# A change to a kernel

A Trainium2 kernel in raw Bass. Each change is traced through the code before it is run; then its result is given, and at the end why.

## The inputs

From the reference program:

~~~python
kernel_name = 'mk_recurrent_d1_jaxref_r4_9cc255'
~~~

The reference program's inputs, by name, type and shape:

~~~text
L0_attn_u: float32 [8, 1024, 256]
L0_attn_D: float32 [256]
L0_attn_Lambda_re: float32 [64]
L0_attn_Lambda_im: float32 [64]
L0_attn_log_dt: float32 [256]
L0_attn_W_re: float32 [256, 64]
L0_attn_W_im: float32 [256, 64]
L0_ffn_w_gate: float32 [704, 256]
L0_ffn_w_up: float32 [704, 256]
L0_ffn_w_down: float32 [256, 704]
~~~

## The kernel

This version passes the check below. Parts that the changes do not touch are left out, as marked.

~~~python
from contextlib import ExitStack
import numpy as np
import concourse.bass as bass
from concourse import mybir
F32 = mybir.dt.float32
F16 = mybir.dt.float16
BF16 = mybir.dt.bfloat16
U32 = mybir.dt.uint32
I32 = mybir.dt.int32
ALU = mybir.AluOpType
ACT = mybir.ActivationFunctionType
AX_X = mybir.AxisListType.X
AX_XY = mybir.AxisListType.XY
RMAX = bass.bass_isa.ReduceOp.max
P = 128
SEQS, LSEQ, H = 8, 1024, 256
NT = SEQS * LSEQ // P
NP = NT // 2
# ... lines 19 to 21 left out
I = 704
BLK = 16
NB = I // BLK
XB = H // BLK
KT = H // P
NC = 2 * (NB + XB)
# ... lines 28 to 35 stand in the diff
SHRINK = 1.0 + 2.0 ** -22
XS = 2.0 ** 11
CS = 2.0 ** 8
MAGIC = 1.5 * 2.0 ** 23
SQ = 0.15625 * 2.0 ** 22
# ... lines 41 to 47 stand in the diff
    def mark(self, ins):
        ins.then_inc(self.sem, 1)
        self.n = self.n + 1
        return ins
    def settle(self, upto=None):
        self.eng.wait_ge(self.sem, self.n if upto is None else upto)
def after(eng, sem, value):
    if not isinstance(value, int) or value > 0:
        eng.wait_ge(sem, value)
def build(nc, u, u_rev, D, Lre, Lim, logdt, Wre, Wim, wg, wu, wd, out):
    kpad = nc.dram_tensor("kpad", (H, 2, 3 * P), F16)
    u_t = u.rearrange("s l h -> (s l) h").rearrange("(t p) h -> p t h", p=P)
    urev = u_rev.rearrange("t p h -> p t h")
    out_t = out.rearrange("s l h -> (s l) h").rearrange("(t p) h -> p t h", p=P)
    with ExitStack() as ctx:
        ctx.enter_context(nc.allow_non_contiguous_dma(reason="a small load of D"))
        def sb(name, shape, dt):
# ... lines 65 to 71 stand in the diff
        wdl = sb("wdl", [P, RT, H], F16)
        id16 = sb("id16", [P, P], F16)
        rstd = sb("rstd", [P, NT], F32)
        nmr = sb("nmr", [P, NT], F32)
        con = sb("con", [P, 8], F32)
        work = sb("work", [P, 14336], F32)
        sm = sb("sm", [P, 864], F32)
# ... lines 79 to 83 left out
        hilo = [carve(2 * I).bitcast(F16).rearrange("p (t c) -> p t c", t=2) for _ in range(2)]
        sg = carve(I)
        hT = [carve(I).bitcast(F16).rearrange("p (c t) -> p c t", c=NC11) for _ in range(2)]
        tpl_words = [carve(4 * 2 * P) for _ in range(2)]
        tpl = [words.bitcast(F16).rearrange("p (r c) -> p r c", c=2 * P) for words in tpl_words]
        LATE = used[0]
        vb = [carve(NC * BLK) for _ in range(2)]
        rbuf = carve(NC * BLK // 2)
        xhl_xT = work[:, used[0]:used[0] + 8 * H]
        xhl_words = carve(4 * H)
        xhl = [xhl_words[:, 2 * H * i:2 * H * (i + 1)].bitcast(F16).rearrange("p (t c) -> p t c", t=2) for i in range(2)]
        xT_words = carve(4 * H)
        xT = [xT_words[:, 2 * H * i:2 * H * (i + 1)].bitcast(F16).rearrange("p (t c k) -> p t c k", t=2, c=4) for i in range(2)]
        xin = [v[:, 2 * I:].rearrange("p (t h) -> p t h", t=2) for v in vb]
        by_blk = [v.rearrange("p (c k) -> p c k", k=BLK) for v in vb]
        d_bf, r_f16 = (rbuf.bitcast(dt).rearrange("p (c k) -> p c k", k=BLK) for dt in (BF16, F16))
# ... lines 100 to 104 left out
        HB, XH = slice(0, 2 * NB), slice(2 * NB, NC)
        bm, s_, rs, fl = (small(NC) for _ in range(4))
        b6 = rs
        shi = small(NC).bitcast(BF16).rearrange("p (c i) -> p c i", i=JI)
        slo = small(NC).bitcast(F16).rearrange("p (c i) -> p c i", i=JI)
# ... lines 110 to 116 stand in the diff
        p_hT2 = ps[:, 0:I].bitcast(F16).rearrange("p (c t) -> p c t", c=NC11)
# ... lines 118 to 129 stand in the diff
        s_wn = sem("s_wn")
        s_d = sem("s_d")
# ... lines 132 to 177 left out
        nm_ok = sem("nm_ok")
        fl_ok = sem("fl_ok")
# ... lines 180 to 186 stand in the diff
        x_r = sem("x_r")
        x_hl = sem("x_hl")
        x_tp = sem("x_tp")
        x_tc = sem("x_tc")
# ... lines 191 to 193 left out
        gu_p = sem("gu_p")
        sg_a = sem("sg_a")
        h_v = sem("h_v")
        v_v = sem("v_v")
        sq_a = sem("sq_a")
        p2_v = sem("p2_v")
# ... lines 200 to 202 left out
        hl_v = sem("hl_v")
        hT_p = sem("hT_p")
# ... lines 205 to 213 stand in the diff
        WW = 2 * RW + 2 * I
        scr, late = [0], [LATE - 1024]
# ... lines 216 to 233 left out
        stt = early[:, 1792:1792 + NT * 6]
        kt = lasting(256)
        kh = lasting(128).bitcast(F16)
        kl = lasting(128).bitcast(F16)
# ... lines 238 to 240 left out
        rn_r = lasting(2 * NT)
# ... lines 242 to 244 left out
        mean, va, sq0, rq = (early[:, 1792 + NT * (6 + i):1792 + NT * (7 + i)] for i in range(4))
        xflat = xh[:, :, :, :, :].rearrange("p q a t c -> p (q a t c)").bitcast(F32)
# ... lines 247 to 268 left out
        def part_of(cols, out, part, width, scale):
            q = r_f16[:, cols, :].rearrange("p (t b) k -> p t (b k)", b=width // BLK)
            o = out[:, :, part * width:(part + 1) * width]
            sc = scale[:, cols, :].rearrange("p c (o i) -> p c o i", o=1)
            return q, o, sc.to_broadcast([P, cols.stop - cols.start, JO, JI])
        def columns(x, ch):
            return slice(0 if ch else 2 * NB, NC if x else 2 * NB)
        def pieces(x, ch):
            c = columns(x, ch)
            if not ch:
                return [c]
            middle = NC // 2 if x else NB
            return [slice(0, middle), slice(middle, c.stop)]
        def pieces_before(it):
            return 2 * it + 1 if not isinstance(it, int) or it > 0 else it + 2
        C_GATE, C_FLOOR, C_DOWN, C_CONV, C_ROUND = range(5)
        w_out = []
        for n in range(8):
            mat, part, k = n // 4, n // 2 % 2, n % 2
            w_out.append((ps[:, 512 * n:512 * n + I // 2].bitcast(F16), wgu[:, part, k, mat * I:mat * I + I]))
        for n in range(5):
            dst, c0, chunks = (wdh, 4 * n, NC11) if n < 3 else (wdl, 4 * (n - 3), RT)
            c = min(4, chunks - c0)
            w_out.append((ps[:, 512 * n:512 * n + 128 * c].bitcast(F16).rearrange("p (c h) -> p c h", h=H),
                          dst[:, c0:c0 + c, :]))
        block = ctx.enter_context(nc.Block())
        NF = NT // 4
# ... lines 296 to 301 stand in the diff
                after(sp, x_r, p - 1)
                sp.dma_start(xin[1 - par], u_t[:, bass.ds(p * 2, 2), :]).then_inc(x_in[par], 16)
            sp.dma_start(dt, bass.AP(logdt.tensor, logdt.offset, [[0, P], [1, H]])).then_inc(s_small, 16)
            for m, w in enumerate((Lre, Lim)):
                dst = (lre, lim)[m]
                for half in range(2):
                    sp.dma_start(dst[64 * half:64 * half + 64, :], w.rearrange("(n o) -> n o", o=1)).then_inc(s_small, 16)
            for m, w in enumerate((Wre, Wim)):
                for half in range(2):
                    sp.dma_start(wn[:, m, :, 64 * half:64 * half + 64],
                                 w.rearrange("(t p) n -> p t n", p=P)).then_inc(s_wn, 16)
            sp.wait_ge(s_const, 2)
            sp.dma_start(dk[0:16, :], D.rearrange("(o g) -> o g", g=16)).then_inc(s_d, 16)
            for m, w in enumerate((wg, wu)):
                base = wraw[:, m * RW:(m + 1) * RW].rearrange("p (t k) -> p t k", k=H)
                sp.dma_start(base[:, 0:RT - 1, :], w[0:(RT - 1) * P, :].rearrange("(t p) k -> p t k", p=P)).then_inc(s_w, 16)
                sp.dma_start(base[0:I - (RT - 1) * P, RT - 1, :], w[(RT - 1) * P:I, :]).then_inc(s_w, 16)
            sp.dma_start(wraw[:, 2 * RW:].rearrange("p (t i) -> p t i", t=2),
                         wd.rearrange("(t p) i -> p t i", p=P)).then_inc(s_w, 16)
            for i in range(4):
                sp.dma_start(gbuf[:, 16 * i:16 * i + 16, :], urev[:, 16 * i:16 * i + 16, :]).then_inc(s_xa[i], 16)
            for p in range(2):
                load_x(p, p)
            sp.wait_ge(k_zero, 1)
            for lo in (0, 2 * P - 1):
                w = P - 1 if lo == 0 else P
                sp.dma_start(kpad.ap()[:, :, lo:lo + w].rearrange("(p a) b i -> p (a b) i", p=P),
                             zero.bitcast(F16).rearrange("p (r i) -> p r i", i=P)[:, :, 0:w]).then_inc(k_pad, 16)
            load_x(2, 0)
            def store_filter():
                sp.wait_ge(k_split, 2)
                for part, src in enumerate((kh, kl)):
                    for a in range(8):
                        sp.dma_start(
                            bass.AP(kpad, part * 3 * P + P - 1 + 16 * a, [[16 * 6 * P, 16], [6 * P, 16], [1, 16]]),
                            src[16 * a:16 * a + 16, :].rearrange("p (g b) -> p g b", b=16)).then_inc(k_dram, 16)
            def load_t(n, par):
# ... lines 339 to 356 stand in the diff
            sp.wait_ge(w_ca, 6)
            load_t(0, 0)
            sp.wait_ge(x_hl, 2 * S_CONV + 4)
            load_t(1, 1)
            with sp.Fori(0, (S_OUT - S_CONV) // 2 - 1) as q:
                for par in range(2):
                    load_x(q * 2 + (S_CONV + par + 3), 1 - par)
                    for k in range(4):
                        load_t(q * 8 + (4 * par + k + 2), k % 2)
            for it in (S_OUT - 2, S_OUT - 1):
# ... lines 367 to 388 stand in the diff
            nc.gpsimd.memset(dk, 0.0).then_inc(s_const, 1)
            for t in (id16[:], id32):
# ... lines 391 to 400 left out
            def tables(it, x, ch):
                cols = columns(x, ch)
                pool.wait_ge(b6_v, it + 1)
# ... lines 404 to 409 stand in the diff
                if ch:
                    own.settle()
                    own.mark(nc.gpsimd.tensor_scalar(ti.bitcast(I32), ei.bitcast(I32), -EXP1, (254 + 11) * EXP1,
                                                     ALU.mult, ALU.add))
                    own.settle()
                    own.mark(nc.gpsimd.tensor_tensor(
                        s_[:, HB].rearrange("p (t b) -> p t b", t=2), b6[:, HB].rearrange("p (t b) -> p t b", t=2),
                        ti.rearrange("p (t o) -> p t o", o=1).to_broadcast([P, 2, NB]), ALU.mult))
                own.settle()
                s2 = s_[:, cols].rearrange("p (c i) -> p c i", i=1).to_broadcast([P, cols.stop - cols.start, JI])
                own.mark(nc.gpsimd.tensor_copy(shi[:, cols, :], s2))
                own.settle()
                nc.gpsimd.tensor_tensor(slo[:, cols, :], s2, shi[:, cols, :], ALU.subtract).then_inc(tb_p, 1)
                if ch:
                    after(pool, gs_a, it - 1)
# ... lines 425 to 444 stand in the diff
                nc.gpsimd.tensor_tensor(q, q, sc, ALU.mult).then_inc(w_v, 1)
            pool.wait_ge(w_max, 1)
# ... lines 447 to 449 left out
            for m in range(2):
                rows = uu[:, 16 + 8 * m:24 + 8 * m, :]
                own.mark(nc.gpsimd.tensor_tensor(rows, rows, wt[:, m, :].rearrange("p (o h) -> p o h", o=1)
                                                 .to_broadcast([P, 8, H]), ALU.mult))
            own.settle()
            nc.gpsimd.tensor_tensor(uu[:, 16:24, :], uu[:, 16:24, :], uu[:, 24:32, :], ALU.add).then_inc(k_aw, 1)
            for n, cols in enumerate((slice(0, RW), slice(2 * RW, WW))):
                pool.wait_ge(w_e, n + 1)
                own.mark(nc.gpsimd.tensor_tensor(wraw[:, cols], we[n], wraw[:, cols], ALU.subtract))
                own.settle()
                nc.gpsimd.tensor_tensor(wraw[:, cols], we[n], wraw[:, cols], ALU.subtract).then_inc(w_rp, 1)
# ... lines 461 to 464 left out
            q, sc = by_block(w_dn, 2 * nbk, WW // BLK)
            nc.gpsimd.tensor_tensor(q, q, sc, ALU.mult).then_inc(w_d, 1)
# ... lines 467 to 473 stand in the diff
                    pool.wait_ge(x_hl, 2 * (it + 3))
# ... lines 475 to 496 stand in the diff
                for t in range(4):
                    tile = gbuf[:, bass.ds(g * 4 + t, 1), :].rearrange("p o h -> p (o h)")
                    ins = nc.scalar.activation(tile, tile, ACT.Identity, scale=rs_c[:, bass.ds(g * 4 + t, 1)],
                                               bias=nm_c[:, bass.ds(g * 4 + t, 1)])
                ins.then_inc(a_xs, 1)
# ... lines 502 to 508 stand in the diff
                    tile = xin[1 - par][:, t, :]
                    ins = nc.scalar.activation(tile, tile, ACT.Identity, scale=rstd[:, bass.ds(p * 2 + t, 1)],
                                               bias=nmr[:, bass.ds(p * 2 + t, 1)])
                ins.then_inc(x_n, 1)
            def x_copy(p, par):
                act.wait_ge(x_tp, p + 1)
                after(act, gu_p, p * 2 - 2)
                nc.scalar.copy(xT[par], p_xT).then_inc(x_tc, 1)
            def h_copy(n, par, src=p_hT):
                act.wait_ge(hT_p, n + 1)
                after(act, dn_p, n - 1)
                nc.scalar.copy(hT[par], src).then_inc(hT_a, 1)
            def silu_gate(m):
                act.wait_ge(gu_p, m + 1)
                after(act, h_v, m)
                nc.scalar.activation(sg, p_gu[:, 0:I], ACT.Silu, scale=con[:, C_GATE:C_GATE + 1]).then_inc(sg_a, 1)
            def silu_out(n, t, par, src=None):
                act.wait_ge(dn_p, n + 1)
# ... lines 527 to 578 stand in the diff
            nc.scalar.activation(dt, dt, ACT.Exp).then_inc(k_exp, 1)
            nc.scalar.activation(lre, lre, ACT.Exp).then_inc(k_exp, 1)
            act.wait_ge(k_log, 1)
            for r in range(8):
                ins = nc.scalar.activation(uu[:, 24 + r, :], ang, ACT.Identity, scale=float(16 * r), bias=phi[:, 2:3])
            ins.then_inc(k_row4, 1)
# ... lines 585 to 588 left out
            for i in range(4):
                act.wait_ge(k_ang, i + 1)
                nc.scalar.activation(uu[:, 8 * i:8 * i + 8, :], uu[:, 8 * i:8 * i + 8, :], ACT.Sin, scale=-6.2831845
                                     ).then_inc(k_sin, 1)
            rows = [(r, r) for r in range(16)] + [(16 + r, 16 * r) for r in range(8)]
            for r, m in rows:
                nc.scalar.activation(kk[:, r, :], lgm, ACT.Exp, scale=float(m)).then_inc(k_sin, 1)
            act.wait_ge(w_v, 2)
            for d, cols in zip(w_d16, W_COLS):
                nc.scalar.activation(d, wraw[:, cols], ACT.Square, scale=float(SQ ** 0.5)).then_inc(w_sq, 1)
            act.wait_ge(w_sq, 3)
            for n, d in enumerate((w_d16[0], w_d16[2])):
# ... lines 601 to 605 left out
                a_scale(2 * n + 1)
            act.wait_ge(ln_ok, 1)
# ... lines 608 to 614 stand in the diff
            act.wait_ge(w_d, 1)
            for k in range(2):
# ... lines 617 to 622 left out
            act.wait_ge(k_pad, 32)
            x_norm(1, 1)
# ... lines 625 to 638 stand in the diff
            act.wait_ge(con_ok, 1)
            with act.Fori(0, (S_OUT - S_CONV) // 2) as q:
                for par in range(2):
                    step(q * 2 + (S_CONV + par), par, True, True, True, True, True, True, cv=True)
            with act.Fori(0, (NP - 4 - S_OUT) // 2) as q:
                for par in range(2):
                    step(q * 2 + (S_OUT + par), par, True, True, True, True, True, True)
            step(NP - 4, 0, True, True, True, True, True, True)
            step(NP - 3, 1, True, True, False, True, True, True)
# ... lines 648 to 653 stand in the diff
                silu_out(NT - 2 + t, t, 1, (None, p_dn2)[t])
        @block.vector
# ... lines 656 to 665 stand in the diff
                    dve.wait_ge(x_n, it + 3)
                if ch:
                    dve.wait_ge(h_v, it * 2)
                own.mark(V.tensor_reduce(bm[:, cols], by_blk[pp][:, cols], AX_X, ALU.max,
                                         apply_absolute_value=True))
                own.settle()
                own.mark(V.scalar_tensor_tensor(s_[:, cols], bm[:, cols], SHRINK / 6.0, fl[:, cols], ALU.mult, ALU.max))
                own.settle()
                own.mark(V.reciprocal(rs[:, cols], s_[:, cols]))
            def scales_and_largest(it, pp, x, ch):
                cols = columns(x, ch)
                if x:
                    dve.wait_ge(x_n, it + 3)
                if ch:
                    dve.wait_ge(h_v, it * 2)
# ... lines 681 to 687 stand in the diff
                    V.tensor_reduce(mt, b6[:, HB].rearrange("p (t b) -> p t b", t=2), AX_X, ALU.max).then_inc(b6_v, 1)
                else:
                    ins.then_inc(b6_v, 1)
                    dve.wait_ge(b6_v, it + 1)
                own.mark(V.reciprocal(rs_p[:, cols], b6[:, cols]))
            def inverse(pp, x, ch, rs=rs):
                own.settle()
                for c in pieces(x, ch):
                    v = by_blk[pp][:, c]
                    sc = rs[:, c].rearrange("p (c k) -> p c k", k=1).to_broadcast([P, c.stop - c.start, BLK])
                    V.tensor_tensor(v, v, sc, ALU.mult).then_inc(v_v, 1)
            def h_largest(it):
                own.settle()
                after(dve, gs_a, it - 1)
                own.mark(V.tensor_reduce(mt, s_[:, HB].rearrange("p (t b) -> p t b", t=2), AX_X, ALU.max))
                own.settle()
                V.tensor_scalar(p2.bitcast(U32), mt.bitcast(U32), EXPONENT, None, ALU.bitwise_and).then_inc(p2_v, 1)
            def h_normalise(it):
                dve.wait_ge(p2_v, it)
# ... lines 707 to 710 left out
            def twice(cols):
                return s_[:, cols].rearrange("p (c i) -> p c i", i=1).to_broadcast([P, cols.stop - cols.start, JI])
            def scale_hi(cols):
                own.settle()
                own.mark(V.tensor_scalar(shi[:, cols, :], twice(cols), XS, None, ALU.mult))
                own.settle()
            def scale_lo(cols):
                own.mark(V.scalar_tensor_tensor(slo[:, cols, :], twice(cols), XS, shi[:, cols, :], ALU.mult, ALU.subtract))
            def round_a(it, pp, n, c):
                dve.wait_ge(sq_a, pieces_before(it) + (n + 1))
                v = by_blk[pp][:, c]
                own.mark(V.scalar_tensor_tensor(v, d_bf[:, c], C0, v, ALU.add, ALU.subtract))
# ... lines 723 to 725 left out
            def x_parts(p, par):
                dve.wait_ge(x_r, p + 1)
                after(dve, x_tp, p - 1)
                for part, scale in enumerate((shi, slo)):
                    q, o, sc = part_of(XH, xhl[par], part, H, scale)
                    V.tensor_tensor(o, q, sc, ALU.mult).then_inc(x_hl, 1)
# ... lines 732 to 743 left out
            def h_parts(p, par, only=(0, 1)):
                own.settle()
                after(dve, hT_p, p * 2 - 2)
                t0, t1 = only[0], only[-1] + 1
                for part, scale in enumerate((shi, slo)):
                    q, o, sc = part_of(slice(NB * t0, NB * t1), hilo[par][:, t0:t1], part, I, scale)
                    ins = V.tensor_tensor(o, q, sc, ALU.mult)
                    own.mark(ins) if part == 0 else ins.then_inc(hl_v, 1)
# ... lines 752 to 754 left out
            V.memset(wraw[64:128, 2 * RW - H:2 * RW], 0.0).then_inc(s_const, 1)
# ... lines 756 to 763 left out
            V.tensor_scalar(ang, dt, lim, float(1.0 / (2.0 * np.pi)), ALU.mult, ALU.mult).then_inc(k_log, 1)
            dve.wait_ge(k_log, 1)
            rows = [(r, r, 0) for r in range(16)] + [(16 + r, 16 * r, 1) for r in range(8)]
            for n, (r, m, k) in enumerate(rows):
                ins = V.tensor_scalar(uu[:, r, :], ang, float(m), phi[:, k:k + 1], ALU.mult, ALU.add)
                if n % 8 == 7:
                    ins.then_inc(k_row, 1)
            for i in range(4):
                dve.wait_ge(k_turn, i + 1)
                turns, angle = kk[:, 8 * i:8 * i + 8, :], uu[:, 8 * i:8 * i + 8, :]
                V.scalar_tensor_tensor(angle, turns, MAGIC, angle, ALU.subtract, ALU.subtract).then_inc(k_ang, 1)
# ... lines 775 to 787 left out
            for m, (a, b) in enumerate(W_MATS):
                ins = V.tensor_reduce(mxi[:, m:m + 1], wbm[:, a:b], AX_X, ALU.max)
                own.mark(ins) if m < 2 else ins.then_inc(w_max, 1)
            dve.wait_ge(k_wn, 1)
            V.tensor_copy(wt, ps[:, 0:512].rearrange("p (m h) -> p m h", m=2)).then_inc(k_wt, 1)
# ... lines 793 to 799 left out
            half = stt.rearrange("p (t s) -> p t s", s=6)
# ... lines 801 to 808 left out
            V.tensor_tensor(va, va, rq, ALU.add).then_inc(v_ok, 1)
# ... lines 810 to 824 left out
            for m, (a, b) in enumerate(W_MATS):
                ins = V.tensor_scalar(wrs[:, a:b], wbm[:, a:b], minv[:, m:m + 1], XS, ALU.mult, ALU.mult)
                own.mark(ins) if m < 2 else ins.then_inc(w_sc, 1)
# ... lines 828 to 842 left out
            V.tensor_scalar(nm_c, rn_r[:, NT:2 * NT], CS, None, ALU.mult).then_inc(nm_ok, 1)
            dve.wait_ge(fl_ok, 1)
            own.mark(V.tensor_copy(rstd[:], ps[:, 0:NT]))
            V.tensor_copy(nmr[:], ps[:, NT:2 * NT]).then_inc(ln_ok, 1)
# ... lines 847 to 859 left out
            V.scalar_tensor_tensor(up, up_d, C0, up, ALU.add, ALU.subtract).then_inc(w_r, 1)
# ... lines 861 to 868 left out
            for i in range(4):
                dve.wait_ge(k_mm, i + 1)
                ins = V.tensor_tensor(
                    ext[:, 1024 * i:1024 * i + 1024].rearrange("p (q h) -> p q h", h=16),
                    ps[:, 1024 * i:1024 * i + 1024].rearrange("p (q h) -> p q h", h=16),
                    mask.rearrange("p (o h) -> p o h", o=1).to_broadcast([P, 64, 16]), ALU.mult)
                ins.then_inc(k_free, 1)
            for m, (lo, src, hi) in enumerate(((gu_lo[0], wraw[:, W_COLS[0]], gu_hi[0]),
# ... lines 877 to 879 left out
                V.tensor_tensor(lo, src, hi, ALU.subtract).then_inc(w_lo, 1)
# ... lines 881 to 893 left out
            def split_filter():
                dve.wait_ge(k_all, 1)
                powers(slice(3, 4))
                own.settle()
                V.tensor_scalar(con[:, C_CONV:C_CONV + 1], mp2[:, 3:4], 1.0 / (XS * CS), None, ALU.mult).then_inc(con_ok, 1)
                own.mark(V.tensor_scalar(kt, kt, minv[:, 3:4], XS, ALU.mult, ALU.mult))
                own.settle()
# ... lines 901 to 907 stand in the diff
                inverse(pp, x, ch, rs_p)
                if gu:
                    h_mult(it * 2, 0, par)
                for n, c in enumerate(parted):
                    round_a(it, pp, n, c)
                last = round_b(pp, cols, own.n)
                dve.wait_ge(tb_p, it + 1)
                if x:
                    last.then_inc(x_r, 1)
                else:
                    own.mark(last)
                if ch:
                    if x:
                        dve.wait_ge(x_r, it + 3)
                    h_parts(it - 1, pp)
# ... lines 923 to 933 stand in the diff
            ktv = kt.rearrange("p (g b) -> p g b", b=16)
            own.mark(V.tensor_reduce(ktv, ext.rearrange("p (g b h) -> p g b h", g=16, h=16), AX_X, ALU.add))
            own.settle()
            own.mark(V.tensor_tensor(ktv[:, :, 0], ktv[:, :, 0], dk, ALU.add))
            own.settle()
# ... lines 939 to 957 stand in the diff
            inverse(1, False, True)
            h_largest(NP)
            own.mark(h_normalise(NP))
            scale_hi(HB)
            scale_lo(HB)
            for t, c in enumerate(pieces(False, True)):
                round_a(NP, 1, t, c)
# ... lines 965 to 979 stand in the diff
            pe.wait_ge(s_wn, 16 * 4)
            pe.wait_ge(k_zero, 1)
            for m in range(2):
                for t in range(2):
                    last = T.transpose(ps[:, 256 * m + 128 * t:256 * m + 128 * t + 128], wn[:, m, t, :], id32)
# ... lines 985 to 987 left out
            T.matmul(ps[:, 0:2 * NT], flip, rn_r, start=True, stop=True).then_inc(fl_ok, 1)
            pe.wait_ge(k_af, 1)
            pe.wait_ge(ln_ok, 1)
            for g in range(16):
                last = T.matmul(ps[:, 256 * g:256 * g + 256],
# ... lines 993 to 996 left out
            for n in range(8):
# ... lines 998 to 1000 left out
                dst = ps[:, 512 * n:512 * n + I // 2].bitcast(F16)
# ... lines 1002 to 1006 left out
            for n in range(5):
# ... lines 1008 to 1011 left out
                dst = ps[:, 512 * n:512 * n + 512].bitcast(F16).rearrange("p (c h) -> p c h", h=H)
# ... lines 1013 to 1018 left out
            def x_transpose(p, par):
                pe.wait_ge(x_hl, p * 2 + 2)
                after(pe, x_tc, p)
                after(pe, hT_a, p * 2 - 5)
# ... lines 1023 to 1025 left out
                last.then_inc(x_tp, 1)
            def gate_up(m, t, par, first):
                if first is not None:
                    pe.wait_ge(x_tc, first)
                after(pe, h_v, m)
                spans = [(0, 512), (512, 1024), (1024, 2 * I)]
                todo = [(0, 0), (0, 1), (1, 0), (1, 1), (2, 0), (3, 0)]
                for n, (c, part) in enumerate(todo):
                    for a, b in spans:
                        last = T.matmul(p_gu[:, a:b], xT[par][:, t, c, :], wgu[:, part, c % 2, a:b],
                                        start=(n == 0), stop=(n == len(todo) - 1))
                last.then_inc(gu_p, 1)
            def h_transpose(n, t, par, dst=p_hT, copied=None):
                after(pe, hT_a, n if dst is p_hT else n - 1)
                if copied is not None:
                    pe.wait_ge(x_tc, copied)
                for c in range(NC11):
                    last = T.transpose(dst[:, c, :], hilo[par][:, t, c * P:c * P + P], id16[:])
                last.then_inc(hT_p, 1)
            def down(n, t, dst=None):
# ... lines 1046 to 1052 stand in the diff
                    last = T.matmul(dst, hT[t][:, c, :], wdl[:, c, :], start=False, stop=(c == RT - 1))
                last.then_inc(dn_p, 1)
            def conv(c8, half):
                pe.wait_ge(t_in[half], c8 * 16 + 16)
# ... lines 1057 to 1063 stand in the diff
                        T.matmul(dst, tpl[half][:, 2 * c + tp, 0:P], col[:, xp, :],
                                 start=(n == 0), stop=False)
                    for n, (tp, xp) in enumerate(((0, 0), (0, 1), (1, 0))):
                        before = col[:, xp, :].rearrange("p (s b) -> p s b", b=BPS)[:, :, 0:BPS - 1]
                        last = T.matmul(dst1, tpl[half][:, 2 * c + tp, P:2 * P], before, start=False, stop=(n == 2))
                last.then_inc(cv_h, 1)
# ... lines 1070 to 1111 stand in the diff
            for t in range(2):
                down(NT - 2 + t, t, (None, p_dn2)[t])
_INS = ["L0_attn_u", "L0_attn_D", "L0_attn_Lambda_re", "L0_attn_Lambda_im", "L0_attn_log_dt", "L0_attn_W_re",
        "L0_attn_W_im", "L0_ffn_w_gate", "L0_ffn_w_up", "L0_ffn_w_down"]
def kernel(**inputs):
# ... lines 1117 to 1121 left out
    rev = np.ascontiguousarray(arrays[u].reshape(NT, P, H)[:, ::-1])
# ... lines 1123 to 1128 left out
    out = nc.dram_tensor("out", (SEQS, LSEQ, H), F32, kind="ExternalOutput").ap()
# ... lines 1130 to 1132 left out
~~~

## The check

Each version is built for the chip and then run in the instruction-level simulator with its race detector on. The run must end, and the outputs must be finite and agree with the reference within bounds. A version can fail by a data race, a semaphore race, a deadlock, NaN or inf, wrong values, a read of memory that it has not written, or a refusal by the build. The simulator fills memory that was never written with NaN and refuses most reads of bytes that still belong to an earlier tile.

## Change 1, to the kernel above

~~~diff
--- before.py
+++ after.py
@@ -28,8 +28,8 @@
 RT = (I + P - 1) // P
 NC11 = 2 * I // P
 JO, JI = 8, 2
-C4 = 4
-NQ = H // C4
+C2 = 2
+NQ = H // C2
 G8 = 8
 EPS = 1e-5
 TINY = 1e-12
@@ -41,7 +41,7 @@
 C0 = 1.375 * 2.0 ** 22
 EXPONENT = 0x7F800000
 EXP1 = 2.0 ** 23
-HALF_Q = H // C4 // 2
+HALF_Q = NQ // 2
 class Steps:
     def __init__(self, eng, sem):
         self.eng, self.sem, self.n = eng, sem, 0
@@ -65,7 +65,7 @@
             return ctx.enter_context(nc.sbuf_tensor(name, shape, dt))
         def sem(name):
             return ctx.enter_context(nc.semaphore(name))
-        xh = sb("xh", [P, NQ, 2, NT, C4], F16)
+        xh = sb("xh", [P, NQ, 2, NT, C2], F16)
         gbuf = sb("gbuf", [P, NT, H], F32)
         wgu = sb("wgu", [P, 2, KT, 2 * I], F16)
         wdh = sb("wdh", [P, NC11, H], F16)
@@ -110,7 +110,6 @@
         mt, p2, ti, ei = small(2), small(2), small(2), small(2)
         gsc = [small(2) for _ in range(2)]
         rs_c, nm_c = small(NT), small(NT)
-        fin = [carved.rearrange("p (t h) -> p t h", t=4) for carved in (xT_words, xhl_words)]
         ps = ctx.enter_context(nc.psum_tensor("ps", [P, 4096], F32))
         p_gu = ps[:, 0:2 * I]
         p_hT = ps[:, 1536:1536 + I].bitcast(F16).rearrange("p (c t) -> p c t", c=NC11)
@@ -118,12 +117,12 @@
         p_dn2 = ps[:, 3072:3072 + H]
         p_dn = ps[:, 2560:3072].rearrange("p (t h) -> p t h", t=2)
         p_cv = ps[:, 3072:3584].rearrange("p (c t) -> p c t", c=G8)
-        rs_p = ps[:, 3584:3584 + NC]
+        rs_p, fl_p = (ps[:, 3584 + NC * i:3584 + NC * i + NC] for i in range(2))
         p_xT = ps[:, 1536:2048].bitcast(F16).rearrange("p (t c k) -> p t c k", t=2, c=4)
         yv = xh[:, :, :, :, :].rearrange("p q a t c -> p (q a t c)").bitcast(F32).rearrange(
             "p (q t c) -> p q t c", q=NQ, t=NT)
-        def by_four(tiles):
-            return tiles.rearrange("p t (q c) -> p t q c", c=C4)
+        def by_two(tiles):
+            return tiles.rearrange("p t (q c) -> p t q c", c=C2)
         def x_part(part, g):
             return xh[:, :, part, bass.ds(g * 4, 4), :].rearrange("p q t c -> p t q c")
         s_small = sem("s_small")
@@ -180,7 +179,6 @@
         ln_ok = sem("ln_ok")
         a_xs = sem("a_xs")
         a_hi = sem("a_hi")
-        a_lv = sem("a_lv")
         a_lp = sem("a_lp")
         x_in = [sem(f"x_in{i}") for i in range(2)]
         x_n = sem("x_n")
@@ -205,9 +203,8 @@
         hT_a = sem("hT_a")
         dn_p = sem("dn_p")
         g_a = sem("g_a")
-        f_in = [sem(f"f_in{i}") for i in range(2)]
+        o_in = sem("o_in")
         f_p = sem("f_p")
-        f_m = [sem(f"f_m{i}") for i in range(2)]
         f_l = sem("f_l")
         f_out = sem("f_out")
         RW = RT * H
@@ -296,6 +293,7 @@
         S_CONV, S_OUT = NP // 4, NP // 4 * 3
         PEEL = 4
         FIRST = (NP - 2 - S_OUT) * 2 + 2
+        LAST = ((4 * FIRST, 4 * FIRST + 4), (4 * FIRST + 4, NT - 1), (NT - 1, NT))
         @block.sync
         def _(sp):
             def load_x(p, par):
@@ -339,18 +337,16 @@
                 after(sp, cv_h, n - 1)
                 sp.dma_start(tpl[par], bass.AP(kpad, n * (4 * 6 * P), [[1, P], [3 * P, 8], [1, 2 * P]])
                              ).then_inc(t_in[par], 16)
-            def final_in(n, par):
-                sp.dma_start(fin[par], u_t[:, bass.ds(n * 4, 4), :]).then_inc(f_in[par], 16)
-            def final_out(n, par):
-                sp.wait_ge(f_m[par], n // 2 * 16 + 16)
-                sp.dma_start(out_t[:, 4 * n:4 * n + 4, :], gbuf[:, 4 * n:4 * n + 4, :]).then_inc(f_out, 16)
+            def copy_input(i):
+                sp.dma_start(out[i:i + 1], u[i:i + 1]).then_inc(o_in, 16)
             for it in range(PEEL):
                 load_x(it + 3, (it + 1) % 2)
-                if it == 1:
+                if it == 2:
                     store_filter()
-            with sp.Fori(0, (S_CONV - PEEL) // 2) as q:
-                for par in range(2):
-                    load_x(q * 2 + (PEEL + par + 3), 1 - par)
+                copy_input(it)
+            for it in range(PEEL, S_CONV):
+                load_x(it + 3, (it + 1) % 2)
+                copy_input(it)
             sp.wait_ge(k_pad, 32)
             sp.wait_ge(k_dram, 16 * 16)
             sp.wait_ge(w_cp, 7)
@@ -367,22 +363,8 @@
                 load_x(it + 3, (it + 1) % 2)
                 for n in range(4 * (it - S_CONV) + 2, min(4 * (it - S_CONV) + 6, H // 4)):
                     load_t(n, n % 2)
-            for it in range(S_OUT, NP - 1):
-                if it + 3 < NP:
-                    load_x(it + 3, (it + 3) % 2)
-                n = 2 * (it - S_OUT)
-                if it == NP - 2:
-                    sp.wait_ge(x_tp, NP)
-                    final_in(FIRST + 1, 1)
-                    sp.wait_ge(gu_p, NT)
-                    final_in(FIRST, 0)
-                for par in range(2):
-                    final_out(n + par, par)
-            for n, (par, t0, t1) in enumerate(((0, 0, 4), (1, 0, 3), (1, 3, 4))):
-                sp.wait_ge(f_l, n + 1)
-                tile = 4 * (FIRST + par)
-                sp.dma_start(out_t[:, tile + t0:tile + t1, :], fin[par][:, t0:t1, :]).then_inc(f_out, 16)
-            sp.wait_ge(f_out, 16 * (FIRST + 3))
+            for it in range(S_OUT, NP - 3):
+                load_x(it + 3, (it + 3) % 2)
         @block.gpsimd
         def _(pool):
             own = Steps(pool, pool_n)
@@ -404,6 +386,7 @@
                 after(pool, hl_v, it - 1)
                 pool.wait_ge(x_hl, it * 2 + 4 if x else 2 * NP)
                 if ch:
+                    after(pool, p2_v, it - 1)
                     own.mark(nc.gpsimd.tensor_scalar(ei.bitcast(I32), mt.bitcast(I32), 1.0 / EXP1, None, ALU.mult))
                 if x:
                     own.mark(nc.gpsimd.tensor_scalar(s_[:, XH], b6[:, XH], XS, None, ALU.mult))
@@ -425,20 +408,17 @@
                     nc.gpsimd.tensor_scalar(p2.bitcast(I32), ei.bitcast(I32), EXP1, None, ALU.mult).then_inc(p2_v, 1)
             def a_low(g):
                 pool.wait_ge(a_hi, g + 1)
-                nc.gpsimd.tensor_tensor(x_part(1, g), by_four(gbuf[:, 4 * g:4 * g + 4, :]), x_part(0, g), ALU.subtract
+                nc.gpsimd.tensor_tensor(x_part(1, g), by_two(gbuf[:, 4 * g:4 * g + 4, :]), x_part(0, g), ALU.subtract
                                         ).then_inc(a_lp, 1)
             def gated(n, half):
                 q0 = HALF_Q * half
                 pool.wait_ge(g_a, n * 4 + 4)
                 pool.wait_ge(cv_e, H // G8 // 2 * (half + 1))
-                gc = by_four(gbuf[:, 4 * n:4 * n + 4, :])[:, :, q0:q0 + HALF_Q, :]
+                gc = by_two(gbuf[:, 4 * n:4 * n + 4, :])[:, :, q0:q0 + HALF_Q, :]
                 yc = yv[:, q0:q0 + HALF_Q, 4 * n:4 * n + 4, :].rearrange("p q t c -> p t q c")
                 nc.gpsimd.tensor_tensor(gc, gc, yc, ALU.mult).then_inc(f_p, 1)
-            def add_input(n, par, products):
-                pool.wait_ge(f_p, products)
-                after(pool, f_m[par], n // 2 * 16)
-                nc.gpsimd.dma_start(gbuf[:, 4 * n:4 * n + 4, :], u_t[:, 4 * n:4 * n + 4, :], accum_op=ALU.add
-                                    ).then_inc(f_m[par], 16)
+            def add_out(t0, t1):
+                nc.gpsimd.dma_start(out_t[:, t0:t1, :], gbuf[:, t0:t1, :], accum_op=ALU.add).then_inc(f_out, 16)
             pool.wait_ge(w_blk, 1)
             for words, b0, b1 in ((w_gu, 0, 2 * nbk), (w_dn, 2 * nbk, WW // BLK)):
                 q, sc = by_block(words, b0, b1)
@@ -467,7 +447,18 @@
             pool.wait_ge(k_max, 1)
             nc.gpsimd.partition_all_reduce(mxo[:, 3:4], mxi[:, 3:4], P, RMAX).then_inc(k_all, 1)
             todo = [(n, half) for half in range(2) for n in range(FIRST)]
-            made = 0
+            made = [0]
+            def some_gated(it, most):
+                ready = [
+                    (n, half) for n, half in todo
+                    if 4 * n + 3 <= it * 2 - 5 and (half == 0 or it >= S_OUT) and (half == 0 or (n, 0) not in todo)]
+                for n, half in sorted(ready, key=lambda job: (-job[1], job[0]))[0:most]:
+                    gated(n, half)
+                    todo.remove((n, half))
+                    made[0] += 1
+                    if half:
+                        pool.wait_ge(f_p, made[0])
+                        add_out(4 * n, 4 * n + 4)
             for it in range(NP):
                 tables(it, it < NP - 2, it >= 1)
                 if it < NP - 2:
@@ -475,22 +466,18 @@
                 else:
                     pool.wait_ge(hl_v, it)
                 if it < S_CONV:
-                    pool.wait_ge(a_lv, it + 1)
                     a_low(it * 2)
-                ready = [] if it < S_CONV + 8 else [
-                    (n, half) for n, half in todo
-                    if 4 * n + 3 <= it * 2 - 5 and (half == 0 or it >= S_OUT) and (half == 0 or (n, 0) not in todo)]
-                for n, half in sorted(ready, key=lambda job: (-job[1], job[0]))[0:2 if it < S_OUT else 3]:
-                    gated(n, half)
-                    todo.remove((n, half))
-                    made += 1
-                    if half:
-                        add_input(n, n % 2, made)
-            for n, half in sorted(todo):
-                gated(n, half)
-                made += 1
-                if half:
-                    add_input(n, n % 2, made)
+                    a_low(it * 2 + 1)
+                if it == S_OUT:
+                    pool.wait_ge(o_in, 16 * SEQS)
+                if it >= S_CONV + 8:
+                    some_gated(it, 2 if it < S_OUT + 2 else 3)
+            some_gated(NP, 2 * FIRST)
+            some_gated(NP, 2 * FIRST)
+            for n, (t0, t1) in enumerate(LAST):
+                pool.wait_ge(f_l, n + 1)
+                add_out(t0, t1)
+            pool.wait_ge(f_out, 16 * (FIRST + len(LAST)))
         @block.scalar
         def _(act):
             def a_scale(g):
@@ -502,7 +489,7 @@
             def a_high(g, count):
                 act.wait_ge(a_xs, count)
                 act.wait_ge(k_max, 1)
-                nc.scalar.activation(x_part(0, g), by_four(gbuf[:, bass.ds(g * 4, 4), :]), ACT.Copy).then_inc(a_hi, 1)
+                nc.scalar.activation(x_part(0, g), by_two(gbuf[:, bass.ds(g * 4, 4), :]), ACT.Copy).then_inc(a_hi, 1)
             def x_norm(p, par):
                 act.wait_ge(x_in[par], (p - par) * 8 + 16)
                 for t in range(2):
@@ -527,52 +514,56 @@
                 nc.scalar.activation(gbuf[:, bass.ds(n, 1), :].rearrange("p o h -> p (o h)"),
                                      p_dn[:, t, :] if src is None else src, ACT.Silu,
                                      scale=gsc[par][:, t:t + 1]).then_inc(g_a, 1)
-            def square(it, pp, x, ch):
-                after(act, hl_v, it - 1)
-                after(act, x_hl, it * 2 + 4 if x else 2 * NP)
-                for n, c in enumerate(pieces(x, ch)):
-                    act.wait_ge(v_v, pieces_before(it) + (n + 1))
-                    nc.scalar.activation(d_bf[:, c], by_blk[pp][:, c], ACT.Square,
-                                         scale=float(SQ ** 0.5)).then_inc(sq_a, 1)
+            def square(it, pp, x, ch, n):
+                if n == 0:
+                    after(act, hl_v, it - 1)
+                    after(act, x_hl, it * 2 + 4 if x else 2 * NP)
+                c = pieces(x, ch)[n]
+                act.wait_ge(v_v, pieces_before(it) + (n + 1))
+                nc.scalar.activation(d_bf[:, c], by_blk[pp][:, c], ACT.Square,
+                                     scale=float(SQ ** 0.5)).then_inc(sq_a, 1)
             def down_scale(p, par):
                 act.wait_ge(p2_v, p + 1)
                 after(act, g_a, p * 2 - 2)
                 nc.scalar.activation(gsc[par], p2, ACT.Copy, scale=con[:, C_DOWN:C_DOWN + 1]).then_inc(gs_a, 1)
             def y_copy(c8):
                 act.wait_ge(cv_h, c8 * 2 + 2)
-                nc.scalar.activation(yv[:, bass.ds(c8 * 2, 2), :, :],
-                                     p_cv.rearrange("p (a c) t -> p a t c", a=2), ACT.Copy,
+                nc.scalar.activation(yv[:, bass.ds(c8 * 4, 4), :, :].rearrange("p q t c -> p q c t"),
+                                     p_cv.rearrange("p (q c) t -> p q c t", c=C2), ACT.Copy,
                                      scale=con[:, C_CONV:C_CONV + 1]).then_inc(cv_e, 1)
-            def step(it, par, x, xt, xn, gu, ch, td, a2=False, cv=False):
+            def step(it, par, x, xt, xn, gu, ch, td, a2=False, cv=False, td1=True):
                 if td:
                     h_copy(it * 2 - 4, 0)
+                    if td1:
+                        if a2:
+                            after(act, a_lp, it * 2 - 4)
+                        silu_out(it * 2 - 5, 1, 1 - par)
                 if a2:
                     a_scale(it * 2)
                 if gu:
                     silu_gate(it * 2)
+                square(it, 1 - par, x, ch, 0)
+                if ch:
+                    square(it, 1 - par, x, ch, 1)
                 if xt:
                     x_copy(it + 1, 1 - par)
-                square(it, 1 - par, x, ch)
-                if ch:
-                    down_scale(it - 1, 1 - par)
                 if xn:
                     x_norm(it + 3, 1 - par)
                 if td:
                     if a2:
-                        act.wait_ge(a_lv, it - 1)
-                        act.wait_ge(a_lp, it - 1)
+                        act.wait_ge(a_lp, it * 2 - 2)
                     silu_out(it * 2 - 4, 0, par)
                 if cv:
                     y_copy(it * 2 - 2 * S_CONV)
+                if gu:
+                    silu_gate(it * 2 + 1)
                 if td:
                     h_copy(it * 2 - 3, 1)
                 if a2:
                     a_high(it * 2, it + (NT // 8 + 1))
                     a_high(it * 2 + 1, it + (NT // 8 + 1))
-                if gu:
-                    silu_gate(it * 2 + 1)
-                if td:
-                    silu_out(it * 2 - 3, 1, par)
+                if ch:
+                    down_scale(it - 1, 1 - par)
                 if cv:
                     y_copy(it * 2 - 2 * S_CONV + 1)
             act.wait_ge(s_small, 16 * 5)
@@ -608,7 +599,7 @@
             x_norm(0, 0)
             for n in range(2, 6):
                 a_scale(2 * n + 1)
-            square(-2, 1, True, False)
+            square(-2, 1, True, False, 0)
             for m in range(2):
                 act.wait_ge(w_g, m + 1)
                 nc.scalar.copy(gu_hi[m], wraw[:, W_COLS[m]]).then_inc(w_h, 1)
@@ -625,14 +616,14 @@
             for n in range(6, 8):
                 a_scale(2 * n + 1)
             weights_out(1, 8)
-            square(-1, 0, True, False)
+            square(-1, 0, True, False, 0)
             weights_out(9, 13)
             x_norm(2, 0)
             act.wait_ge(w_cp, 7)
             act.wait_ge(w_ca, 6)
             x_copy(0, 0)
             for it in range(PEEL):
-                step(it, it % 2, True, True, True, True, it >= 1, it >= 2, a2=True)
+                step(it, it % 2, True, True, True, True, it >= 1, it >= 2, a2=True, td1=it >= 3)
             with act.Fori(0, (S_CONV - PEEL) // 2) as q:
                 for par in range(2):
                     step(q * 2 + (PEEL + par), par, True, True, True, True, True, True, a2=True)
@@ -648,6 +639,7 @@
             step(NP - 2, 0, False, True, False, True, True, True)
             step(NP - 1, 1, False, False, False, True, True, True)
             step(NP, 0, False, False, False, False, True, True)
+            silu_out(NT - 3, 1, 0)
             for t in range(2):
                 h_copy(NT - 2 + t, t, (p_hT, p_hT2)[t])
             for t in range(2):
@@ -656,10 +648,6 @@
         def _(dve):
             own = Steps(dve, dve_n)
             V = nc.vector
-            def a_low(g):
-                dve.wait_ge(a_hi, g + 1)
-                V.tensor_tensor(x_part(1, g), by_four(gbuf[:, bass.ds(g * 4, 4), :]), x_part(0, g), ALU.subtract
-                                ).then_inc(a_lv, 1)
             def scales(it, pp, x, ch):
                 cols = columns(x, ch)
                 if x:
@@ -681,7 +669,7 @@
                 own.mark(V.tensor_reduce(bm[:, cols], by_blk[pp][:, cols], AX_X, ALU.max,
                                          apply_absolute_value=True))
                 own.settle()
-                ins = V.scalar_tensor_tensor(b6[:, cols], bm[:, cols], SHRINK / 6.0, fl[:, cols], ALU.mult, ALU.max)
+                ins = V.scalar_tensor_tensor(b6[:, cols], bm[:, cols], SHRINK / 6.0, fl_p[:, cols], ALU.mult, ALU.max)
                 if ch:
                     own.mark(ins)
                     own.settle()
@@ -901,7 +889,7 @@
                 V.tensor_copy(kh, kt).then_inc(k_split, 1)
                 dve.wait_ge(k_split, 1)
                 V.tensor_tensor(kl, kt, kh, ALU.subtract).then_inc(k_split, 1)
-            def step(it, par, x, gu, ch, a2=False):
+            def step(it, par, x, gu, ch):
                 pp = 1 - par
                 cols, parted = columns(x, ch), pieces(x, ch)
                 scales_and_largest(it, pp, x, ch)
@@ -923,11 +911,11 @@
                 if x:
                     own.settle()
                     x_parts(it + 2, par)
-                if a2:
-                    a_low(it * 2 + 1)
                 if gu:
                     h_mult(it * 2 + 1, 1, par)
             own.mark(V.tensor_scalar(fl[:, HB], fl[:, HB], con[:, C_FLOOR:C_FLOOR + 1], None, ALU.add))
+            own.settle()
+            own.mark(V.tensor_copy(fl_p, fl))
             own.settle()
             dve.wait_ge(k_free, 4)
             dve.wait_ge(s_d, 16)
@@ -939,19 +927,18 @@
             V.tensor_reduce(mxi[:, 3:4], kt, AX_X, ALU.max, apply_absolute_value=True).then_inc(k_max, 1)
             for it in range(PEEL):
                 start = own.n
-                step(it, it % 2, True, True, it >= 1, True)
+                step(it, it % 2, True, True, it >= 1)
                 if it == 1:
                     split_filter()
             per_step = own.n - start
-            def loop(s0, s1, a2):
+            def loop(s0, s1):
                 start = own.n
                 with dve.Fori(0, (s1 - s0) // 2) as q:
                     for par in range(2):
                         own.n = q * (2 * per_step) + (start + par * per_step)
-                        step(q * 2 + (s0 + par), par, True, True, True, a2)
+                        step(q * 2 + (s0 + par), par, True, True, True)
                 own.n = start + per_step * (s1 - s0)
-            loop(PEEL, S_CONV, True)
-            loop(S_CONV, NP - 2, False)
+            loop(PEEL, NP - 2)
             step(NP - 2, 0, False, True, True)
             step(NP - 1, 1, False, True, True)
             scales(NP, 1, False, True)
@@ -965,15 +952,10 @@
                 own.mark(round_b(1, c, own.n))
                 h_parts(NP - 1, 1, (t,))
             dve.wait_ge(cv_e, H // G8)
-            for par, t0, t1 in ((0, 0, 4), (1, 0, 3), (1, 3, 4)):
-                tiles = slice(4 * (FIRST + par) + t0, 4 * (FIRST + par) + t1)
-                dve.wait_ge(g_a, tiles.stop)
-                g4 = gbuf[:, tiles, :]
-                gc = by_four(g4)
-                own.mark(V.tensor_tensor(gc, gc, yv[:, :, tiles, :].rearrange("p q t c -> p t q c"), ALU.mult))
-                own.settle()
-                dve.wait_ge(f_in[par], 16)
-                V.tensor_tensor(fin[par][:, t0:t1, :], fin[par][:, t0:t1, :], g4, ALU.add).then_inc(f_l, 1)
+            for t0, t1 in LAST:
+                dve.wait_ge(g_a, t1)
+                gc = by_two(gbuf[:, t0:t1, :])
+                V.tensor_tensor(gc, gc, yv[:, :, t0:t1, :].rearrange("p q t c -> p t q c"), ALU.mult).then_inc(f_l, 1)
         @block.tensor
         def _(pe):
             T = nc.tensor
@@ -1046,7 +1028,7 @@
                 dst = p_dn[:, t, :] if dst is None else dst
                 pe.wait_ge(hT_a, n + 1)
                 if dst is not p_dn2:
-                    after(pe, g_a, n - 1)
+                    after(pe, g_a, n)
                 for c in range(NC11):
                     T.matmul(dst, hT[t][:, c, :], wdh[:, c, :], start=(c == 0), stop=False)
                 for c in range(RT):
@@ -1057,7 +1039,7 @@
                 if half == 0:
                     after(pe, cv_e, c8)
                 for c in range(4):
-                    col = xh[:, bass.ds(c8 * 2 + half, 1), :, :, c].rearrange("p q a t -> p (q a) t")
+                    col = xh[:, (c8 * 4 + half * 2) + c // 2, :, :, c % 2]
                     dst = p_cv[:, 4 * half + c, :]
                     dst1 = dst.rearrange("p (s b) -> p s b", b=BPS)[:, :, 1:BPS]
                     for n, (tp, xp) in enumerate(((0, 0), (0, 1), (1, 0))):
@@ -1070,42 +1052,32 @@
             def step(it, par, x, gu, td, cv=False):
                 if td:
                     pe.wait_ge(hl_v, it - 1)
-                    h_transpose(it * 2 - 4, 0, par)
+                    h_transpose(it * 2 - 4, 0, par, copied=min(it + 1, NP))
+                    if it > 2:
+                        down(it * 2 - 5, 1)
                 if gu:
                     gate_up(it * 2, 0, par, it + 1)
                 if x:
                     x_transpose(it + 1, 1 - par)
                 if td:
                     down(it * 2 - 4, 0)
+                if gu:
+                    gate_up(it * 2 + 1, 1, par, None)
                 if cv:
-                    pe.wait_ge(a_lv, NT // 8)
-                    pe.wait_ge(a_lp, NT // 8)
+                    pe.wait_ge(a_lp, NT // 4)
                     conv(it * 2 - 2 * S_CONV, 0)
                     conv(it * 2 - 2 * S_CONV, 1)
                 if td:
                     h_transpose(it * 2 - 3, 1, par, copied=it + 2 if x else None)
-                if gu:
-                    gate_up(it * 2 + 1, 1, par, None)
-                if td:
-                    down(it * 2 - 3, 1)
                 if cv:
                     conv(it * 2 - 2 * S_CONV + 1, 0)
                     conv(it * 2 - 2 * S_CONV + 1, 1)
             x_transpose(0, 0)
-            for it in range(PEEL):
-                step(it, it % 2, True, True, it >= 2)
-            with pe.Fori(0, (S_CONV - PEEL) // 2) as q:
-                for par in range(2):
-                    step(q * 2 + (PEEL + par), par, True, True, True)
-            with pe.Fori(0, (S_OUT - S_CONV) // 8) as q:
-                for k in range(8):
-                    step(q * 8 + (S_CONV + k), k % 2, True, True, True, True)
-            with pe.Fori(0, (NP - 2 - S_OUT) // 2) as q:
-                for par in range(2):
-                    step(q * 2 + (S_OUT + par), par, True, True, True)
-            step(NP - 2, 0, True, True, True)
+            for it in range(NP - 1):
+                step(it, it % 2, True, True, it >= 2, S_CONV <= it < S_OUT)
             step(NP - 1, 1, False, True, True)
             step(NP, 0, False, False, True)
+            down(NT - 3, 1)
             for t in range(2):
                 pe.wait_ge(hl_v, NP + t)
                 h_transpose(NT - 2 + t, t, 1, (p_hT, p_hT2)[t])
~~~

### Trace

1. The hunks, in order.
- C4 becomes C2. NQ goes 64 to 128 and HALF_Q 32 to 64. `xh` is [P,128,2,64,2] F16.
- `fin` is dropped. `fl_p` is added in PSUM columns 3704:3824 beside `rs_p`. `by_two` replaces `by_four`.
- `a_lv`, `f_in` and `f_m` go; `o_in` and `LAST` come.
- SP copies `u` into `out`, moves the filter store to it == 2, and drops the final loads and stores.
- Pool tables gain a `p2_v` wait. Pool takes every `a_low` and adds gbuf into `out` by accumulating DMA.
- ACT: `square` is split per piece, the silu of the odd tile moves into the next step, and `down_scale` goes to the end, ahead only of the second `y_copy`.
- DVE: `a_low` goes, `fl_p` is read, the loops merge, the tail is shorter.
- PE: `down` waits `g_a` n, `conv` is reindexed, the step is reordered and unrolled.

2. Layout. Per partition `xh` holds 128\*2\*64\*2 = 32768 F16, as before. Channel 8\*c8+4\*half+c should sit at q = 4\*c8+2\*half+c//2, slot c%2, and `conv` indexes exactly that. `y_copy` writes q 4\*c8..+3, permuted to [P,4,2,64] against PSUM `(q c) t`. One q block is 256 F16 = 512 B for x and 64\*2\*4 = 512 B for y, so y covers only columns whose convolutions ended under `cv_h` >= 2\*c8+2. `gated` half 1 starts at q 64 = channel 128, matching 16 `y_copy` calls per half. Consistent.

3. Does anything else use `fl_p`'s bytes? They lie in bank 7. Weight item 7 uses ps[3584:3936], an overlap: PE writes it and ACT reads it. ACT issues `weights_out(1, 8)` and then `square(-1, 0, True, False, 0)`. The DVE code for x pair 1 is left out. However, `round_a` waits `sq_a` at pieces_before(-1)+1 = 2, which is that very square. Pair 1 must be rounded before step 0, and nothing printed between the `fl` add and step 0 does it, so it precedes the new copy. ACT is strict FIFO, hence the item 7 read is over; the PE write preceded that read. The ext products in bank 7 were read by DVE before `k_free`, and PE's item 7 depends on them. The second weight group uses banks 0 to 4. In the main loop bank 7 belongs to DVE alone. `own.settle()` stands before and after the copy. One PSUM input plus SBUF `bm` is legal for VectorE.

4. Low halves. Pool step it runs groups 2it and 2it+1 after `a_hi` >= g+1, giving `a_lp` = 16 after it = 7, which PE's `NT // 4` matches. ACT at it = 3 overwrites tile 1 after `a_lp` >= 2, tile 2 after >= 4; at it = 7 it writes tile 9 after >= 10 and tile 10 after >= 12. At it = 8, tiles 11 and 12 are in groups 2 and 3, already covered. Waiting cycle? ACT step it needs only Pool step it-2, while Pool step it needs `a_high` in ACT step it. No cycle arises.

5. PE and ACT order. Step it: PE transposes 2it-4, runs down(2it-5), gate_up(2it), x_transpose(it+1), down(2it-4), gate_up(2it+1), conv, transpose 2it-3.
- Step 2 skips the odd down; step 3 transposes tile 2 and runs down(1) with `hT_a` >= 2 and `g_a` >= 1. ACT step 3 then does h_copy(2), silu_out(1).
- down(2) waits `g_a` >= 2. Bank 5 is therefore never read and written together.
- h_transpose(2it-4) shares bank 3 with `p_xT` and waits `x_tc` min(it+1, NP), met by x_copy(it) in the previous ACT step; at it = 32 the value is 32, met by x_copy(31). x_transpose(it+1) waits `hT_a` 2it-3, met by h_copy(2it-4) at ACT's start.
- ACT's second `silu_gate` waits for gate_up(2it+1). That needs `h_v` 2it+1, from h_mult(2it), whose gate ACT already made.
- `y_copy` precedes that gate on ACT; PE's conv follows gate_up, which does not need it.
- End: step 32 does down 59 and 60, then 61, 62, 63. ACT mirrors this.

6. Does `silu_out` read a stale `gsc`, now that `down_scale` goes to the end of the step, ahead only of the second `y_copy`? silu_out(2it-4) uses the value of down_scale(it-2), from step it-1. It waits `dn_p` 2it-3, from down(2it-4), which waits `hT_a` 2it-3, from h_copy(2it-4), issued after down_scale on FIFO ACT. The chain orders it. The overwrite waits `g_a` 2it-4, which includes silu_out(2it-5). Parity: tile 61 is pair 30 and reads gsc[0]; down_scale(31) wrote gsc[1]. Correct.

7. Pool's `ei`. The added wait `p2_v` it-1 is met by tables(it-1); at it = 1 it is skipped. The `gs_a` it-1 wait now ends with ACT step it-1, but follows the `tb_p` increment, so DVE is not held in a cycle.

8. Squares. With ch false `pieces` gives one piece and the code calls n = 0 only; otherwise both. The counts match `pieces_before`. DVE marks per step are uniform, since `per_step` comes from it = 3, and loop(4, 30) has 26 steps, an even number.

9. Output. SP issues 4+4 = 8 copies of `u`, so `o_in` = 128, and Pool waits 16\*8 at it = 24 before any `add_out`. FIRST = 14, LAST = (56,60),(60,63),(63,64). Each half-1 job waits `f_p` at all products so far before its DMA. some_gated(32) admits 4n+3 <= 59, all n <= 13. That makes 14+3 = 17 adds, and the final wait is 272. Tile ranges are disjoint, so the lost-addition hazard that the Trainium skill's DMA page describes for overlapping accumulates does not apply. Accumulation issues from GpSimd, as that page requires. The last three ranges wait `f_l`, attached to DVE's products, which wait `g_a` 60, 63, 64.

10. SP. load_x(5) at it = 2 needs `x_r` 4, given in DVE step 1; `split_filter` follows that step, so the moved `store_filter` is met. Loads end at x pair 31. The filter waits follow all copies, and load_t(n) still waits `cv_h` n-1, reachable within the same PE step.

11. Weighing: no failure was followed through. The riskiest new access is the `fl_p` write in bank 7 against ACT's read of weight item 7; it closes by `round_a`'s `sq_a` wait, with its exact place in left-out lines. Next comes `gsc`, closed by the `hT_a` and `dn_p` chain. The forecast is a pass.

Verdict before the run: it passes the check (chance of passing: 77 in 100).

### Result

The version passed the check. It also gave the right result on a Trainium2 chip.

## Why change 1 passed

A near version failed with a data race:

~~~text
PsumBankConflict: PSUM bank conflict (core 0): PE WRITE(ps) and the earlier Activation READ(ps) both use PSUM bank 3, partitions 0-31, and nothing orders them: the earlier instruction is Activation instruction #119 and engine PE is only synchronized with Activation instructions through #118.
Prior Instruction I-1152 : ACT TensorCopy wait:S[gu_p]>=2 out=[dt.float16@work_set+25600:[[28672, 128], [1, 1024]]] in=[dt.float16@ps_set+3072:[[8192, 128], [1, 1024]]]  update:S[x_tc]++1
[cut]
~~~

From that version to this one:

~~~diff
--- before.py
+++ after.py
@@ -1053,5 +1053,5 @@
                 if td:
                     pe.wait_ge(hl_v, it - 1)
-                    h_transpose(it * 2 - 4, 0, par)
+                    h_transpose(it * 2 - 4, 0, par, copied=min(it + 1, NP))
                     if it > 2:
                         down(it * 2 - 5, 1)
~~~

Banks decide it. `p_xT = ps[:, 1536:2048]` is bank 3, and `p_hT` starts at column 1536 too. The PE transpose into `p_hT` at the head of a step must follow ACT's read of `p_xT` in `x_copy`.

From it = 3 on, `after(pe, hT_a, n ...)` with n = 2it-4 is met by h_copy(2it-5), which ACT issues after x_copy(it) in step it-1 (at it = 32 the last copy is x_copy(31), in step 30). At it = 2, n is 0, so `after` emits no wait. The remaining `pe.wait_ge(hl_v, it - 1)` reaches ACT through `sq_a`. ACT step 1 issues both its `square` calls before x_copy(2), so that chain stops short of the copy.

`copied=min(it + 1, NP)` gives `x_tc` >= 3 at it = 2, which x_copy(2) raises.

The near version lacks only that argument. Its message names ACT TensorCopy I-1152, `S[gu_p]>=2`, a read of `ps` in bank 3. `after(act, gu_p, p * 2 - 2)` gives 2 for p = 2, so it is x_copy(2). PE is ordered only through #118, likely the second square. The rule comes from the message and the Trainium skill's PSUM page: two engines on one bank and quadrant at once collide.

The trace in hindsight. The forecast was right. Step 5 decided it: it saw that `h_transpose` "shares bank 3 with `p_xT`" and that `x_tc` min(it+1, NP) closes it. It did not single out it = 2, where the `hT_a` wait vanishes. Step 11 ranked `fl_p` and `gsc` above that risk.

Step 4 is false in "ACT step it needs only Pool step it-2": `down_scale(it - 1, ...)` waits `p2_v` >= it, raised by Pool tables(it). The `a_lp` wait alone reaches back to step it-2. No cycle follows, since tables(it) precedes `a_low` and `a_high` precedes `down_scale`.

Step 3 rested on left-out lines for pair 1's rounding, bank 7's weight item and its PE dependence. The pass settles that doubt for the checker, and the chip's result was right.

To carry over. When work on one engine is reordered around a PSUM read, recheck each wait that covered the read only through a neighbour, above all in the first trip, where a helper such as `after` emits nothing for a count of 0.
